# A change to a kernel

A Trainium2 kernel in raw Bass. Each change is traced through the code before it is run; then its result is given, and at the end why.

## The inputs

From the reference program:

~~~python
kernel_name = 'mk_gps_d1_gnn_r32_6d92fe'
~~~

The reference program's inputs, by name, type and shape:

~~~text
x: float32 [625, 1024]
src: int32 [10000]
dst: int32 [10000]
L0_gnn_W: float32 [4, 1024, 256]
L0_gnn_a_l: float32 [4, 256]
L0_gnn_a_r: float32 [4, 256]
L0_mix_w_qkv: float32 [1024, 3072]
L0_mix_w_o: float32 [1024, 1024]
L0_ffn_weight: float32 [1024, 1024]
L0_ffn_bias: float32 [1024]
~~~

## The kernel

This version passes the check below. Parts that the changes do not touch are left out, as marked.

~~~python
import concourse.bass as bass
from concourse import mybir
from contextlib import ExitStack
def gps_layer(nc, x, edges, a_lr, weights, ffn_weights, bias, out):
    f32, f32r, bf16 = mybir.dt.float32, mybir.dt.float32r, mybir.dt.bfloat16
    f16, i16, i32, fp8 = mybir.dt.float16, mybir.dt.int16, mybir.dt.int32, mybir.dt.float8e4
    ALU, ACT = mybir.AluOpType, mybir.ActivationFunctionType
    AX = mybir.AxisListType
    ds = bass.ds
    N, D = x.shape
    P = 125
    NT = N // P
    KT = D // 128
    HEADS, F = 4, 256
    CH = 512
    DK, PAIR = 64, 128
    NPAIR = D // PAIR
    HP = NPAIR // 2
    E = edges.shape[1]
    ET = E // P
    QUAD = 4
    assert NT * P == N and ET * P == E
    SPART = (N + 2) // 3
    NB = NT * 3
    UT = 2
    USLOTS = UT * 128
    UNITS = (E + NB * (USLOTS - 1)) // USLOTS
    TILES = UNITS * UT
    ULOAD = 4
    UPAD = (UNITS + ULOAD - 1) // ULOAD * ULOAD
    BATCH, TWO = 8, 2
    BG = BATCH // TWO
    NROUTE = ET // BATCH
    NOH = (TILES + BATCH - 1) // BATCH
    RSLOTS = 4
    OHSLOTS = 10
    CODE0 = 1024
    assert CODE0 + P * SPART < 0x7C00 and 2 * SPART <= 512 and NT == 5 and ET % BATCH == 0
    MAGIC = 12582912.0
    NEG = -1.0e38
    NEG_FLOOR = -4.0e37
    SLOPE, LN_EPS, DEN_EPS = 0.2, 1e-5, 1e-6
    Z_CH, KV_CH = 2, 4
    N1 = N // 2 // 2 * 2
    HALVES = [(slice(0, N1), slice(0, N1)), (slice(N1 - N % 2, N), slice(N1, N))]
    ELS = 4
    RQ = (Z_CH + KV_CH) * KT
    ZU = Z_CH * KT
    UPS = 2 * NT
    NU = D // CH * KT
    FABS = 8
    DLOW = QUAD + 3
    ctx = ExitStack()
    with ctx:
        base = (nc.sbuf_base + 31) // 32 * 32
        AREA = 60480
        RAW, WHI, WLO = 126016, 134208, 142400
        KVO, CNT, MSK, ELB, GAT = 150592, 154752, 161024, 167296, 172320
        PHI, TERN, TMP, FRAW, IOTA, END = 174752, 184992, 193184, 203424, 207520, 209472
        ctx.enter_context(nc.sbuf_tensor("arena", [128, END], mybir.dt.uint8))
        def at(name, shape, dtype, offset):
            return nc.alloc_sbuf_tensor_at(name, shape, dtype, offset=base + offset)
        def sb(name, shape, dtype=f32):
            return ctx.enter_context(nc.sbuf_tensor(name, shape, dtype))
# ... lines 65 to 67 left out
        z_parts = at("z_parts", [P, 4, NT, CH], f32r, AREA)
        z_hi, z_lo = [z_parts[:, 0], z_parts[:, 3]], [z_parts[:, 1], z_parts[:, 2]]
        k_sb = at("k_sb", [P, NT, CH], f32, AREA + 40960)
        v_sb = at("v_sb", [P, NT, HP, 2, DK + 1], f32, AREA + 51200)
# ... lines 72 to 90 left out
        HOME = AREA + 61696
# ... lines 92 to 100 left out
        OH_AT = [o + 5376 * i for o in (AREA + 30720, CNT) for i in range(5)]
# ... lines 102 to 121 left out
        quant_rows = at("quant_rows", [P, 2, D], bf16, AREA)
        junk = [at("junk", [P, ELS, F], f32, AREA + 30720 + 5 * 5376), at("junk_late", [P, ELS, F], f32, FRAW)]
        centred = at("centred", [P, NT, D], f32, RAW)
        f_raw = at("f_raw", [128, 2, CH], f32, FRAW)
        f_more = at("f_more", [128, FABS - 2, CH], f32, GAT)
        above = at("above", [128, 2, CH], fp8, IOTA)
        bias_sb = at("bias_sb", [P, D], f32, PHI)
        quant_t = at("quant_t", [128, 2, KT, 128], bf16, PHI + 4096)
        tmp = at("tmp", [P, NT, CH], f32, TMP)
        rows = at("rows", [P, 2, D], f32, TMP)
        ident = sb("ident", [128, 128])
        ident_bf = at("ident_bf", [128, 128], bf16, AREA + 8192)
        ones = sb("ones", [128, 128])
        zeros = sb("zeros", [P, CH], f16)
        bn = sb("bn", [P, 4, 6])
        mv = sb("mv", [P, 2])
        ln = sb("ln", [P, NT, 9])
        elr = sb("elr", [P, NT, 2 * HEADS])
        sm = sb("sm", [P, UPS, 6])
        ssum = sb("ssum", [P, UPS])
        rsum = sb("rsum", [P, UPS])
        den = sb("den", [P, 2, 2 * NPAIR])
        amax = sb("amax", [P, NT])
        extremes = sb("extremes", [P, NT, 6])
        abs_sum = sb("abs_sum", [128, NU + 1])
        scales = sb("scales", [128, 8])
        ps = ctx.enter_context(nc.psum_tensor("ps", [128, 8, 512], f32))
        pt_ps = ps[:, 5:8, :].rearrange("p b (c q) -> p (b c) q", q=128)
        AGG = 7
        def sem(name):
            return ctx.enter_context(nc.semaphore(name))
        edges_in, alr_in, alr_late_in, bias_in = sem("edges_in"), sem("alr_in"), sem("alr_late_in"), sem("bias_in")
        act_hi_in = sem("act_hi_in")
        x_in = [sem(f"x_in{t}") for t in range(NT)]
        raw_in = [sem(f"raw_in{s}") for s in range(QUAD)]
        f_in = [sem(f"f_in{s}") for s in range(2)]
        consts = sem("consts")
        zeros_in = sem("zeros_in")
        kv_zero = sem("kv_zero")
        edge, masks, totals, ranked = sem("edge"), sem("masks"), sem("totals"), sem("ranked")
        routes, route_used = sem("routes"), sem("route_used")
        slots, count_out = sem("slots"), sem("count_out")
        cols_p, cols_ps, cols_ready = sem("cols_p"), sem("cols_ps"), sem("cols_ready")
        oh_ready, oh_used = sem("oh_ready"), sem("oh_used")
        count_done = sem("count_done")
        bank_free = sem("bank_free")
        ln_s, ln_r, ln_std = sem("ln_s"), sem("ln_r"), sem("ln_std")
        row_mid, row_ready, row_t = sem("row_mid"), sem("row_ready"), sem("row_t")
        act_ready = sem("act_ready")
        up = sem("up")
        w_hi_ready, w_ready = sem("w_hi_ready"), sem("w_ready")
        w_lo_z, w_neg = sem("w_lo_z"), sem("w_neg")
        lo_in = [sem(f"lo_in{s}") for s in range(QUAD)]
        abs_in = [sem(f"abs_in{s}") for s in range(FABS)]
        buckets_in = sem("buckets_in")
        w_used = sem("w_used")
        proj_done = sem("proj_done")
        z_hi_ready, z_used = sem("z_hi_ready"), sem("z_used")
        el = sem("el")
        diag_ready = sem("diag_ready")
        el_ps, el_free = sem("el_ps"), sem("el_free")
        st = sem("st")
        exps = sem("exps")
        pr = sem("pr")
        pt_done, pt_hi_ready, pt_ready = sem("pt_done"), sem("pt_hi_ready"), sem("pt_ready")
        agg_done, agg_free = sem("agg_done"), sem("agg_free")
        rs = sem("rs")
        k_min, k_exp, k_ready = sem("k_min"), sem("k_exp"), sem("k_ready")
        q_done, q_min, q_exp, q_ready = sem("q_done"), sem("q_min"), sem("q_exp"), sem("q_ready")
        ones_v, kv_done, kv_free = sem("ones_v"), sem("kv_done"), sem("kv_free")
        f_abs, fscale, fs_ps = sem("f_abs"), sem("fscale"), sem("fs_ps")
        f_above, f_tern = sem("f_above"), sem("f_tern")
        num_done, at_den, at_rec, attn_ready = sem("num_done"), sem("at_den"), sem("at_rec"), sem("attn_ready")
        attn_t, attn_hi, attn_lo = sem("attn_t"), sem("attn_hi"), sem("attn_lo")
        wo_done, x1, centred_in = sem("wo_done"), sem("x1"), sem("centred_in")
        ln_b, ln_p = sem("ln_b"), sem("ln_p")
        gm, gm_ps = sem("gm"), sem("gm_ps")
        held, quant, rounded = sem("held"), sem("quant"), sem("rounded")
        quant_ps, quant_ready = sem("quant_ps"), sem("quant_ready")
        biased, ffn_done, y_ready, stored = sem("biased"), sem("ffn_done"), sem("y_ready"), sem("stored")
        LNB = 10
        PARTS = [(0, CH), (CH, D)]
        LAST_PARTS = [(0, CH), (CH, CH + CH // 2), (CH + CH // 2, D)]
        NUNIT = HEADS * NT
        UNIT_STEPS = [5, 6, 7, 9, 10, 11, 12, 13, 14, 15]
        PHI_UNIT = UNIT_STEPS.index(KT + 1)
        EL_STEP = 1
        def unit(u):
            return u // NT, u % NT
        def abs_home(u):
            return f_raw[:, u % FABS, :] if u % FABS < 2 else f_more[:, u % FABS - 2, :]
        def lo_count(n):
            return n // QUAD - (0 if n % QUAD >= DLOW % QUAD else 1)
        def row_ps(t, b):
            return ps[:, (5, 3)[t % 2] + b, :].rearrange("p (c q) -> p c q", q=128)[:, :, :P]
        def stream_q(i):
            return RQ + i if i < QUAD else RQ + QUAD + 2 * (i - QUAD) + 1
        def stream_o(i):
            return RQ + QUAD + 2 * i if i < NU - QUAD else RQ + NU + i
        NSTREAM = RQ + 2 * NU
        EARLY = RQ + QUAD
        PB = [3, 3, 2]
        def parts_of(t):
            return LAST_PARTS if t == NT - 1 else PARTS
        def part_bank(t, i):
            return 2 * (t % 2) + i
        def quant_bank(b):
            return ps[:, 6 + b, :256].bitcast(bf16)
        block = ctx.enter_context(nc.Block())
        @block.sync
        def _(sp):
            CUTS = [(0, P // 16 * 16), (P // 16 * 16, P)]
            for lo, hi in CUTS:
                sp.dma_start(edge_i[lo:hi, :, :], edges.rearrange("a (p t) -> p a t", p=P)[lo:hi, :, :])\
                  .then_inc(edges_in, 16)
            for t in range(NT):
# ... lines 238 to 242 left out
            def load_quad(q, split=False):
                for s in range(QUAD):
                    if not split:
                        sp.wait_ge(w_ready, q * QUAD + (s + 1 - QUAD))
                    elif isinstance(q, int) and (q - 1) * QUAD + s < DLOW:
                        sp.wait_ge(w_lo_z, s + 1)
                    else:
                        sp.wait_ge(w_neg, q * QUAD + (s + 1 - QUAD - DLOW))
                    sp.dma_start(w_raw[:, s, :], weights[ds(q * QUAD + s, 1)].rearrange("a p n -> p (a n)"))\
                      .then_inc(raw_in[s], 16)
            def load_abs(u):
                sp.dma_start(abs_home(u), ffn_weights[u]).then_inc(abs_in[u % FABS], 16)
# ... lines 255 to 259 left out
                             bass.AP(a_lr.tensor, 0, [[0, hi - lo], [D, 2], [1, CH]])).then_inc(alr_in, 16)
                sp.dma_start(alr_last[lo:hi, :], bass.AP(a_lr.tensor, 2 * D - F, [[0, hi - lo], [1, F]])).then_inc(alr_in, 16)
            QA = EARLY // QUAD + 1
            load_quad(2, split=True)
            for u in range(FABS, NU):
                sp.wait_ge(f_abs, u - FABS + 1)
                load_abs(u)
            with sp.Fori(3, QA) as q:
                load_quad(q, split=True)
            for s in range(2):
                sp.wait_ge(el_ps, 2 * 2)
                sp.dma_start(f_raw[:, s, :], ffn_weights[s]).then_inc(f_in[s], 16)
            with sp.Fori(QA, NSTREAM // QUAD) as q:
                load_quad(q)
                for s in range(2):
                    u = q * 2 + (s + 2 - 2 * QA)
                    sp.wait_ge(f_tern, u - 1)
                    sp.dma_start(f_raw[:, s, :], ffn_weights[ds(u, 1)].rearrange("a p n -> p (a n)"))\
                      .then_inc(f_in[s], 16)
            for u in range(2 + 2 * (NSTREAM // QUAD - QA), NU):
                sp.wait_ge(f_tern, u - 1)
                sp.dma_start(f_raw[:, u % 2, :], ffn_weights[u]).then_inc(f_in[u % 2], 16)
            sp.wait_ge(q_done, 1)
            for lo, hi in CUTS:
                sp.dma_start(bias_sb[lo:hi, :], bass.AP(bias.tensor, 0, [[0, hi - lo], [1, D]])).then_inc(bias_in, 16)
            for t in range(NT):
                for i, (lo, hi) in enumerate(parts_of(t)):
                    sp.wait_ge(y_ready, 2 * t + i + 1)
                    for r0, r1 in CUTS:
                        sp.dma_start(out[t * P + r0:t * P + r1, lo:hi], x_sb[r0:r1, t, lo:hi]).then_inc(stored, 16)
            sp.wait_ge(stored, 2 * 16 * (2 * NT + 1))
        @block.gpsimd
        def _(pool):
            pool.memset(zeros[:], 0.0).then_inc(zeros_in, 1)
            pool.iota(count_iota[:], [[1, SPART], [0, TWO]], base=0, channel_multiplier=0,
                      allow_small_or_imprecise_dtypes=True).then_inc(consts, 1)
            pool.memset(ones[:], 1.0).then_inc(consts, 1)
            pool.memset(ones_h[:], 1.0).then_inc(consts, 1)
            pool.memset(ident[:], 0.0).then_inc(consts, 1)
            pool.wait_ge(consts, 4)
            pool.affine_select(out=ident[:], in_=ident[:], compare_op=ALU.not_equal, fill=1.0, base=0,
                               pattern=[[-1, 128]], channel_multiplier=1).then_inc(consts, 1)
            pool.affine_select(out=below[:], in_=ones_h[:], compare_op=ALU.is_gt, fill=0.0, base=0,
                               pattern=[[1, P]], channel_multiplier=-1).then_inc(consts, 1)
            pool.iota(unit_no[:], [[0, 1]], base=0, channel_multiplier=1,
                      allow_small_or_imprecise_dtypes=True).then_inc(consts, 1)
            pool.memset(hops[:, 0:NB - 1:2], float(SPART)).then_inc(consts, 1)
            pool.memset(hops[:, 1:NB - 1:2], float(512 - SPART)).then_inc(consts, 1)
            pool.memset(hops[:, NB - 1:NB], 0.0).then_inc(consts, 1)
            def lo_quad(q):
                for s in range(QUAD):
                    pool.wait_ge(w_hi_ready, q * QUAD + (s + 1))
                    pool.tensor_tensor(w_lo[:, s, :], w_raw[:, s, :], w_hi[:, s, :].bitcast(f32),
                                       ALU.subtract).then_inc(w_ready, 1)
            lo_quad(0)
            pool.memset(kv_blocks[:], 0.0).then_inc(kv_zero, 1)
            for n in range(DLOW, EARLY):
                pool.wait_ge(w_neg, n + 1 - DLOW)
                pool.dma_start(w_lo[:, n % QUAD, :], weights[n], accum_op=ALU.add).then_inc(lo_in[n % QUAD], 16)
            pool.wait_ge(w_neg, EARLY - DLOW)
            pool.sem_inc(w_ready, EARLY - QUAD)
            def lo_q(i):
                pool.wait_ge(w_hi_ready, stream_q(i) + 1)
                pool.tensor_tensor(w_lo[:, i % QUAD, :], w_raw[:, stream_q(i) % QUAD, :],
                                   w_hi[:, i % QUAD, :].bitcast(f32), ALU.subtract).then_inc(w_ready, 1)
            def lo_o(i):
                c, k = i // KT, i % KT
                pool.wait_ge(w_hi_ready, stream_o(i) + 1)
                pool.tensor_tensor(wo_lo[:, k, c * CH:(c + 1) * CH], w_raw[:, stream_o(i) % QUAD, :],
                                   wo_hi[:, k, c * CH:(c + 1) * CH].bitcast(f32),
                                   ALU.subtract).then_inc(w_ready, 1)
            for i in range(NU):
                lo_o(i)
                if i + QUAD < NU:
                    lo_q(i + QUAD)
            pool.wait_ge(bias_in, 2 * 16)
            for t in range(NT):
                pool.wait_ge(centred_in, t + 1)
                if t == NT - 1:
                    pool.wait_ge(quant, 4)
                for lo in range(0, D, D // 4):
                    sl = slice(lo, lo + D // 4)
                    pool.tensor_tensor(x_sb[:, t, sl], x_sb[:, t, sl], bias_sb[:, sl], ALU.add).then_inc(biased, 1)
        @block.scalar
        def _(act):
            def hi_unit(slot):
                act.activation(w_hi[:, slot, :], w_raw[:, slot, :], ACT.Copy).then_inc(w_hi_ready, 1)
            def row(t):
                if t >= 2:
                    act.wait_ge(row_t, 2 * (t - 1))
                act.wait_ge(ln_r, 5 * (t + 1))
                act.activation(rows[:, t % 2, :], x_sb[:, t, :], ACT.Identity, bias=ln[:, t, 8:9], scale=ln[:, t, 6:7])\
                   .then_inc(row_ready, 1)
            def root(t):
                act.wait_ge(ln_s, 5 * t + 5)
                act.activation(ln[:, t, 1:2], ln[:, t, 0:1], ACT.Sqrt).then_inc(ln_std, 1)
            def split_rows(t):
                for b in range(2):
                    act.wait_ge(row_t, 2 * t + b + 1)
                    act.activation(act_hi[:, 4 * b:4 * b + 4, t * P:(t + 1) * P], row_ps(t, b),
                                   ACT.Copy).then_inc(act_hi_in, 1)
            def abs_of(u):
                act.wait_ge(abs_in[u % FABS], 16 * (u // FABS + 1))
                act.activation(abs_home(u), abs_home(u), ACT.Abs, accum_out=abs_sum[:, u:u + 1]).then_inc(f_abs, 1)
            def first_hi(s):
                act.wait_ge(raw_in[s], 16)
                hi_unit(s)
            root(0)
            row(0)
            first_hi(0)
            root(1)
            split_rows(0)
            first_hi(1)
            row(1)
            root(2)
            first_hi(2)
            split_rows(1)
            first_hi(3)
            row(2)
            root(3)
            split_rows(2)
            row(3)
            root(4)
            split_rows(3)
            row(4)
            split_rows(4)
            for u in range(2):
                abs_of(u)
            def step_split(ci, k, q):
                s = k % QUAD
                act.wait_ge(raw_in[s], q * 16 + 16)
                if k < KT - 1:
                    act.wait_ge(w_used, ci * (KT - 1) + (k + 1))
                else:
                    act.wait_ge(proj_done, ci * NT + NT)
                hi_unit(s)
                if not isinstance(ci, int) or ci * KT + k + QUAD >= DLOW:
                    act.activation(w_lo[:, s, :], w_raw[:, s, :], ACT.Copy, scale=-1.0).then_inc(w_neg, 1)
            def split_z(c, sources):
                for nt in range(NT):
                    act.wait_ge(bank_free, c * NT + (nt + 1))
                    act.activation(z_hi[c][:, nt, :], sources[:, nt, :], ACT.Copy).then_inc(z_hi_ready, 1)
            for k in range(KT - 1):
                step_split(0, k, k // QUAD + 1)
                for u in ((), (), (), (2, 3), (4,), (5, 6), (7,))[k]:
                    abs_of(u)
            for nt in range(NT):
                act.wait_ge(proj_done, nt + 1)
                act.wait_ge(z_used, nt + 1)
                act.activation(tmp[:, nt, :], ps[:P, nt, :], ACT.Copy).then_inc(bank_free, 1)
            step_split(0, KT - 1, 2)
            abs_of(8)
            for k in range(KT - 1):
                if k == QUAD:
                    act.wait_ge(route_used, NROUTE)
                    split_z(0, tmp)
                step_split(1, k, 2 + (k // QUAD + 1))
                for u in ((9, 10), (11, 12), (13, 14), (15,), (), (), ())[k]:
                    abs_of(u)
            z_late = z_lo[1].bitcast(f32)
            for nt in range(NT):
                act.wait_ge(proj_done, NT + (nt + 1))
                act.activation(z_late[:, nt, :], ps[:P, nt, :], ACT.Copy).then_inc(bank_free, 1)
            step_split(1, KT - 1, 4)
            act.wait_ge(count_done, 8)
            for nt in range(NT):
                act.activation(counts[:, nt, :2 * SPART], ps[:P, nt, :2 * SPART], ACT.Copy).then_inc(count_out, 1)
            for b in range(3):
                n = min(2, NT - 2 * b)
                act.activation(counts[:, 2 * b:2 * b + n, 2 * SPART:],
                               ps[:P, NT + b, :n * SPART].rearrange("p (n s) -> p n s", s=SPART)[:, :, :N - 2 * SPART],
                               ACT.Copy).then_inc(count_out, 1)
            act.dma_start(alr_late[:, :2, :], bass.AP(a_lr.tensor, CH, [[0, P], [F, 2], [1, F]])).then_inc(alr_late_in, 16)
            act.dma_start(alr_late[:, 2, :], bass.AP(a_lr.tensor, D + CH, [[0, P], [1, F]])).then_inc(alr_late_in, 16)
            split_z(1, z_late)
            def copy_k(j):
                for nt in range(NT):
                    act.wait_ge(proj_done, (j * 2 + Z_CH) * NT + (nt + 1))
                    act.wait_ge(k_ready, j * NT + (nt + 1))
                    act.activation(tmp[:, nt, :], ps[:P, nt, :], ACT.Copy).then_inc(bank_free, 1)
            def exp_k(j):
                for nt in range(NT):
                    act.wait_ge(k_min, j * NT + (nt + 1))
                    act.activation(k_sb[:, nt, :], k_sb[:, nt, :], ACT.Exp).then_inc(k_exp, 1)
            def exps_of(u, un):
                b = u % 2
                act.wait_ge(st, un * 6 + 6)
                act.wait_ge(pr, un * 2 + 1)
                act.activation(exp_a[:], score[:, b, :], ACT.Exp, bias=sm[:, u, 2:3]).then_inc(exps, 1)
                act.activation(exp_b[:], score[:, b, :], ACT.Exp, bias=sm[:, u, 3:4], scale=SLOPE).then_inc(exps, 1)
            with act.Fori(0, 2) as j:
                for g in range(2 * KT):
                    if g == EL_STEP + 1:
                        act.wait_ge(el_ps, j * 2 + 2)
                        for a in range(2):
                            act.activation(el_rows[:, a, :].rearrange("p (c q) -> p c q", q=P),
                                           pt_ps[:P, a * NT:(a + 1) * NT, :P], ACT.Copy).then_inc(el_free, 1)
                        exps_of(0, j * UPS)
                    if g in UNIT_STEPS:
                        u = UNIT_STEPS.index(g)
                        act.wait_ge(pt_done, j * UPS + (u + 1))
                        act.wait_ge(agg_done, j * UPS + (u + 1))
                        act.activation(pt_hi[:], pt_ps[:P, 0:NT, :P], ACT.Copy).then_inc(pt_hi_ready, 1)
                        if u + 1 < UPS:
                            exps_of(u + 1, j * UPS + (u + 1))
                    if g == KT - 1:
                        copy_k(j)
                    elif g == 2 * KT - 1:
                        for nt in range(NT):
                            act.wait_ge(proj_done, (j * 2 + (Z_CH + 1)) * NT + (nt + 1))
                            act.wait_ge(ones_v, 1)
                            act.wait_ge(kv_done, j * 2 + 1)
                            act.activation(v_sb[:, nt, :, :, 0:DK],
                                           ps[:P, nt, :].rearrange("p (r h f) -> p r h f", h=2, f=DK),
                                           ACT.Copy).then_inc(bank_free, 1)
                    ci = j * 2 + (Z_CH + g // KT)
                    step_split(ci, g % KT, ci * 2 + (g % KT // QUAD + 1))
                    if g == KT - 1:
                        exp_k(j)
            def hi_at(dst, pos):
                act.wait_ge(raw_in[pos % QUAD], 16 * (pos // QUAD + 1))
                act.activation(dst, w_raw[:, pos % QUAD, :], ACT.Copy).then_inc(w_hi_ready, 1)
            def hi_q(i):
                if i + QUAD < NU:
                    if i % 2 == 0:
                        act.wait_ge(w_used, (Z_CH + KV_CH) * (KT - 1) + i // 2 + 1)
                    else:
                        act.wait_ge(q_done, i + 1)
                    hi_at(w_hi[:, i % QUAD, :], stream_q(i + QUAD))
            def exp_q(r):
                for h, (_, kept) in enumerate(HALVES):
                    act.wait_ge(q_min, 2 * r + h + 1)
                    act.activation(q_t[:, r, kept], q_t[:, r, kept], ACT.Exp).then_inc(q_exp, 1)
            def attn_hi_part(t, b):
                act.wait_ge(attn_t, 2 * t + b + 1)
                act.activation(act_hi[:, 4 * b:4 * b + 4, t * P:(t + 1) * P],
                               ps[:, 4 + b, :].rearrange("p (c q) -> p c q", q=128)[:, :, :P],
                               ACT.Copy).then_inc(attn_hi, 1)
            act.wait_ge(agg_done, NUNIT + 1)
            act.wait_ge(kv_done, 2 * 2 + 1)
# ... lines 500 to 506 left out
            def second_ln(t):
                act.wait_ge(ln_b, LNB * t + 2)
                act.activation(ln[:, t, 1:2], ln[:, t, 0:1], ACT.Sqrt).then_inc(ln_std, 1)
                act.wait_ge(ln_b, LNB * t + 5)
                act.activation(centred[:, t, :], x_sb[:, t, :], ACT.Identity, bias=ln[:, t, 7:8]).then_inc(centred_in, 1)
# ... lines 512 to 518 left out
            def round_rows(t, h):
                act.wait_ge(quant, 2 * t + h + 1)
                if t >= 2 and h == 0:
                    act.wait_ge(quant_ps, 2 * (t - 1))
                act.activation(quant_rows[:, t % 2, h * CH:(h + 1) * CH], rows[:, t % 2, h * CH:(h + 1) * CH],
                               ACT.Copy, bias=-MAGIC).then_inc(rounded, 1)
            def copy_quant_t(t, b):
                act.wait_ge(quant_ps, 2 * t + b + 1)
                if t >= 2:
                    act.wait_ge(ffn_done, 2 * (t - 1))
                act.activation(quant_t[:, t % 2, 4 * b:4 * b + 4, :P],
                               quant_bank(b).rearrange("p (c q) -> p c q", q=128)[:, :, :P],
                               ACT.Copy).then_inc(quant_ready, 1)
            act.wait_ge(ln_b, LNB * NT)
            act.activation(ident_bf[:], ident[:], ACT.Copy).then_inc(rounded, 1)
            for h in range(2):
                round_rows(0, h)
# ... lines 536 to 542 left out
        def _(dve):
# ... lines 544 to 580 left out
            def row_sums():
                dve.wait_ge(edge, 10)
                dve.tensor_tensor_scan(upto[:, 1:], member[:], member[:], 0.0, ALU.add, ALU.max).then_inc(edge, 1)
                dve.wait_ge(edge, 11)
                dve.tensor_tensor(row_tot[:], upto[:, ET::ET], upto[:, 0:NB * ET:ET], ALU.subtract).then_inc(masks, 1)
            def codes():
                dve.tensor_scalar(edge_t[:, 7, :], e_dst, float(SPART), float(CODE0), ALU.mult, ALU.add).then_inc(edge, 1)
                dve.wait_ge(edge, 12)
                dve.scalar_tensor_tensor(edge_t[:, 8, :], edge_t[:, 2, :], -float(P * SPART), edge_t[:, 7, :],
                                         ALU.mult, ALU.add).then_inc(edge, 1)
                dve.wait_ge(edge, 13)
                dve.scalar_tensor_tensor(edge_t[:, 9, :], edge_t[:, 3, :], -float(SPART), edge_t[:, 8, :],
                                         ALU.mult, ALU.add).then_inc(edge, 1)
                dve.wait_ge(edge, 14)
                dve.tensor_tensor(edge_v[:], edge_t[:, 9, :], e_src, ALU.add).then_inc(edge, 1)
# ... lines 596 to 633 left out
            def unit_columns():
                dve.wait_ge(consts, 10)
                dve.scalar_tensor_tensor(out=passed[:], in0=bucket[:, 2, :], scalar=unit_no[:], in1=hops[:],
                                         op0=ALU.is_le, op1=ALU.mult, accum_out=unit_at_p[:]).then_inc(cols_p, 1)
            def unit_row():
                dve.wait_ge(cols_ps, 1)
                dve.tensor_copy(unit_col[:], ps[:1, 6, :UPAD]).then_inc(cols_ready, 1)
# ... lines 641 to 644 left out
                def of(t, n):
                    return t[:, BATCH * i:BATCH * (i + 1)].rearrange("p (g o t) -> p g o t", o=1, t=TWO).broadcast_to([P, BG, n, TWO])
                def counted(n):
                    return count_iota[:P, :n, :].rearrange("p (o n) t -> p o n t", o=1).broadcast_to([P, BG, n, TWO])
# ... lines 649 to 664 left out
            def count_onehots(i):
                slot, g = i % OHSLOTS, min(BATCH, TILES - BATCH * i) // TWO
                if i >= OHSLOTS:
                    dve.wait_ge(oh_used, i - OHSLOTS + 1)
                def of(t, n):
                    return t[:, BATCH * i:BATCH * i + TWO * g].rearrange("p (g o t) -> p g o t", o=1, t=TWO).broadcast_to([128, g, n, TWO])
                def counted(n):
                    return count_iota[:, :n, :].rearrange("p (o n) t -> p o n t", o=1).broadcast_to([128, g, n, TWO])
                dve.tensor_tensor(onehot_d[slot][:, :g], counted(P), of(slot_d, P), ALU.is_equal).then_inc(oh_ready, 1)
                dve.tensor_tensor(onehot_s[slot][:, :g], counted(SPART), of(slot_s, SPART), ALU.is_equal).then_inc(oh_ready, 1)
            def statistics(t):
                dve.wait_ge(x_in[t], 2 * 16)
                for h in range(2):
                    dve.bn_stats(bn[:, h, :], x_sb[:, t, h * CH:(h + 1) * CH]).then_inc(ln_s, 1)
                dve.wait_ge(ln_s, 5 * t + 2)
                dve.bn_aggr(mv[:], bn[:, :2, :].rearrange("p a b -> p (a b)")).then_inc(ln_s, 1)
                dve.wait_ge(ln_s, 5 * t + 3)
                dve.tensor_scalar(ln[:, t, 0:1], mv[:, 1:2], LN_EPS, None, ALU.add).then_inc(ln_s, 1)
                dve.tensor_scalar(ln[:, t, 7:8], mv[:, 0:1], -1.0, None, ALU.mult).then_inc(ln_s, 1)
            def root(t):
                dve.wait_ge(ln_std, t + 1)
                for i in range(4):
                    rstd_step(i, ln[:, t, :], ln_r, 5 * t)
                dve.wait_ge(ln_r, 5 * t + 4)
                dve.tensor_scalar(ln[:, t, 8:9], ln[:, t, 7:8], ln[:, t, 6:7], None, ALU.mult).then_inc(ln_r, 1)
            def split_lo(t):
                for b in range(2):
                    sl = (slice(None), slice(4 * b, 4 * b + 4), slice(t * P, (t + 1) * P))
                    dve.wait_ge(act_hi_in, 2 * t + b + 1)
                    dve.tensor_tensor(act_lo[sl], row_ps(t, b), act_hi[sl].bitcast(f32), ALU.subtract).then_inc(act_ready, 1)
            def weight_lo(n):
                dve.wait_ge(w_hi_ready, n + 1)
                dve.tensor_tensor(w_lo[:, n % QUAD, :], w_raw[:, n % QUAD, :], w_hi[:, n % QUAD, :].bitcast(f32),
                                  ALU.subtract).then_inc(w_lo_z, 1)
# ... lines 699 to 718 left out
            weight_lo(5)
            place_sums()
            unit_columns()
            weight_lo(6)
            dve.wait_ge(row_t, 2 * NT)
            dve.sem_inc(z_used, NT)
            dve.wait_ge(edge, 15)
            dve.wait_ge(ranked, 16)
            dve.wait_ge(consts, 6)
            for i in range(NROUTE):
                route_onehots(i)
                if i == 2:
                    unit_row()
            z_late = z_lo[1].bitcast(f32)
            def z_dots(c, nt, heads=(0, 1)):
                src = (tmp, z_late)[c]
                for a in heads:
                    for side in range(2):
                        if a == 0 and side == 0:
                            dve.wait_ge(bank_free, c * NT + (nt + 1))
                            dve.wait_ge(el, (c * NT + nt) * ELS + 1)
                        col = side * HEADS + 2 * c + a
                        dve.scalar_tensor_tensor(
                            out=junk[c][:, 2 * a + side, :], in0=src[:, nt, a * F:(a + 1) * F], scalar=1.0,
                            in1=alr[c][2 * side + a], op0=ALU.mult, op1=ALU.mult,
                            accum_out=elr[:, nt, col:col + 1]).then_inc(el, 1)
            def z_low(c, nt):
                dve.wait_ge(el, (c * NT + nt) * ELS + (ELS + 1))
                dve.wait_ge(z_hi_ready, c * NT + (nt + 1))
                dve.tensor_tensor(z_lo[c][:, nt, :], (tmp, z_late)[c][:, nt, :], z_hi[c][:, nt, :].bitcast(f32),
                                  ALU.subtract).then_inc(z_used, 1)
            def diagonals(j):
                for a in range(2):
                    if j > 0:
                        dve.wait_ge(el_ps, a + 1)
                    col = 2 * j + a
                    dve.tensor_tensor(diag[:, a, :, :],
                                      ident[:P, :P].rearrange("p (a q) -> p a q", a=1).broadcast_to([P, NT, P]),
                                      elr[:, :, col:col + 1].broadcast_to([P, NT, P]), ALU.mult).then_inc(diag_ready, 1)
            def scale_of():
                dve.wait_ge(fs_ps, 1)
                dve.tensor_scalar(scales[:, 0:1], ps[:, 7, 0:1], 1.0 / (D * D), None, ALU.mult).then_inc(fscale, 1)
                dve.wait_ge(fscale, 2)
                dve.tensor_scalar(scales[:, 1:2], scales[:, 0:1], 0.5, None, ALU.mult).then_inc(fscale, 1)
                dve.tensor_scalar(scales[:, 2:3], scales[:, 0:1], -0.5, None, ALU.mult).then_inc(fscale, 1)
                dve.wait_ge(fscale, 4)
            dve.wait_ge(alr_in, 2 * 2 * 16)
            dve.sem_inc(el, 1)
            z_dots(0, 0)
            decode()
            dve.wait_ge(f_abs, NU)
            dve.reduce_sum(abs_sum[:, NU:NU + 1], abs_sum[:, :NU], axis=AX.X).then_inc(fscale, 1)
            for i in range(7):
                count_onehots(i)
            scale_of()
            for i in range(7, OHSLOTS):
                count_onehots(i)
            z_low(0, 0)
            for nt in range(1, 3):
                z_dots(0, nt)
                z_low(0, nt)
            for i in range(OHSLOTS, NOH):
                count_onehots(i)
            for nt in range(3, NT):
                z_dots(0, nt)
                z_low(0, nt)
            diagonals(0)
            dve.wait_ge(count_out, 8)
            dve.tensor_scalar(no_edge[:], counts[:], 0.0, NEG, ALU.is_equal, ALU.mult).then_inc(up, 1)
            dve.wait_ge(el, NT * ELS + 1)
            dve.sem_inc(k_ready, NT)
            dve.memset(v_sb[:, :, :, :, DK:DK + 1], 1.0).then_inc(ones_v, 1)
            dve.sem_inc(pr, 1)
            def phi_min(j, nt):
                dve.wait_ge(bank_free, (j * 2 + Z_CH) * NT + (nt + 1))
                dve.tensor_scalar(k_sb[:, nt, :], tmp[:, nt, :], 0.0, None, ALU.min).then_inc(k_min, 1)
            def phi_end(j, nt):
                dve.wait_ge(k_exp, j * NT + (nt + 1))
                dve.scalar_tensor_tensor(k_sb[:, nt, :], tmp[:, nt, :], 1.0, k_sb[:, nt, :],
                                         ALU.add, ALU.max).then_inc(k_ready, 1)
            def scores(u, j):
                a, dt = unit(u)
                un = j * UPS + u
                er = sm[:, u, 5:6]
                s0 = un * 6
                dve.tensor_scalar(er, elr[:, dt, ds(j * 2 + (HEADS + a), 1)], 0.0, None, ALU.add).then_inc(st, 1)
                dve.tensor_tensor_reduce(
                    out=score[:, u % 2, :], in0=no_edge[:, dt, :N],
                    in1=el_rows[:, a, :], scale=1.0, scalar=2 * NEG,
                    op0=ALU.add, op1=ALU.max, accum_out=sm[:, u, 0:1]).then_inc(st, 1)
                dve.wait_ge(st, s0 + 2)
                dve.tensor_scalar(sm[:, u, 1:2], sm[:, u, 0:1], er, NEG_FLOOR, ALU.add, ALU.max).then_inc(st, 1)
                dve.wait_ge(st, s0 + 3)
                dve.scalar_tensor_tensor(sm[:, u, 4:5], sm[:, u, 1:2], SLOPE, sm[:, u, 1:2],
                                         ALU.mult, ALU.max).then_inc(st, 1)
                dve.wait_ge(st, s0 + 4)
                dve.tensor_tensor(sm[:, u, 2:3], er, sm[:, u, 4:5], ALU.subtract).then_inc(st, 1)
                dve.scalar_tensor_tensor(sm[:, u, 3:4], er, SLOPE, sm[:, u, 4:5],
                                         ALU.mult, ALU.subtract).then_inc(st, 1)
            def probs(u, j):
                a, dt = unit(u)
                un = j * UPS + u
                dve.wait_ge(exps, un * 2 + 2)
                dve.tensor_tensor(exp_a[:], exp_a[:], exp_b[:], ALU.max).then_inc(pr, 1)
                dve.wait_ge(pr, un * 2 + 2)
                dve.tensor_tensor_reduce(out=prob[:, u % 2, :], in0=exp_a[:], in1=counts[:, dt, :N], scale=1.0,
                                         scalar=0.0, op0=ALU.mult, op1=ALU.add,
                                         accum_out=ssum[:, u:u + 1]).then_inc(pr, 1)
            def take(u, j):
                un = j * UPS + u
                dve.wait_ge(pt_hi_ready, un + 1)
                dve.tensor_tensor(pt_lo[:], pt_ps[:P, 0:NT, :P], pt_hi[:].bitcast(f32),
                                  ALU.subtract).then_inc(pt_ready, 1)
            def add_gat(u, j):
                a, dt = unit(u)
                un = j * UPS + u
                dve.tensor_scalar(rsum[:, u:u + 1], ssum[:, u:u + 1], 1e-30, None, ALU.max).then_inc(rs, 1)
                dve.wait_ge(rs, un * 2 + 1)
                dve.reciprocal(rsum[:, u:u + 1], rsum[:, u:u + 1]).then_inc(rs, 1)
                dve.wait_ge(rs, un * 2 + 2)
                dve.wait_ge(agg_done, un + 2)
                cols = ds(j * 2 * F + a * F, F)
                dve.scalar_tensor_tensor(x_sb[:, dt, cols], ps[:P, AGG, :F], rsum[:, u:u + 1],
                                         x_sb[:, dt, cols], ALU.mult, ALU.add).then_inc(agg_free, 1)
            for j in range(2):
# ... lines 844 to 851 left out
                else:
                    for nt in range(NT):
                        z_low(1, nt)
                for u in range(UPS):
                    if u == PHI_UNIT:
# ... lines 857 to 869 left out
                if j == 0:
                    for nt, a in late:
                        z_dots(1, nt, [a])
                    dve.wait_ge(el, Z_CH * NT * ELS + 1)
                    diagonals(1)
                for b in range(2):
# ... lines 876 to 883 left out
            def ternary(u):
                b, c, k = u % 2, u // KT, u % KT
                dve.wait_ge(f_in[b], 16 * (u // 2 + 1))
                if u >= 2:
                    dve.wait_ge(f_tern, u - 1)
                dve.tensor_scalar(above[:, b, :], f_raw[:, b, :], scales[:, 1:2], None, ALU.is_gt,
                                  saturate=False).then_inc(f_above, 1)
                dve.wait_ge(f_above, u + 1)
                dve.scalar_tensor_tensor(tern[:, k, c * CH:(c + 1) * CH], f_raw[:, b, :], scales[:, 2:3],
                                         above[:, b, :], ALU.is_lt, ALU.subtract,
                                         saturate=False).then_inc(f_tern, 1)
# ... lines 895 to 911 left out
            def num_of(b):
                return ps[:P, 7 - b, :PB[b] * (PAIR + 2)].rearrange("p (r f) -> p r f", f=PAIR + 2)
            def den_of(t, b):
                return den[:, t % 2, 6 * b:6 * b + 2 * PB[b]].rearrange("p (r h) -> p r h", h=2)
            def attn_split(t, b):
                dve.wait_ge(attn_hi, 2 * t + b + 1)
                sl = (slice(None), slice(4 * b, 4 * b + 4), slice(t * P, (t + 1) * P))
                dve.tensor_tensor(act_lo[sl], ps[:, 4 + b, :].rearrange("p (c q) -> p c q", q=128)[:, :, :P],
                                  act_hi[sl].bitcast(f32), ALU.subtract).then_inc(attn_lo, 1)
            def q_ps(r, h):
                cols, kept = HALVES[h]
                return ps[:, 2 * (r % 2) + h, kept.start - cols.start:kept.stop - cols.start]
# ... lines 924 to 941 left out
            def minimum(t, i):
                lo, hi = parts_of(t)[i]
                dve.tensor_reduce(extremes[:, t, 2 * i + 1:2 * i + 2], x_sb[:, t, lo:hi], axis=AX.X,
                                  op=ALU.min).then_inc(x1, 1)
            def second_ln(t):
# ... lines 947 to 949 left out
                for i, (lo, hi) in enumerate(parts):
                    p = 2 * t + i
                    dve.wait_ge(wo_done, p + 1)
                    dve.tensor_tensor_reduce(out=x_sb[:, t, lo:hi], in0=ps[:P, part_bank(t, i), :hi - lo],
                                             in1=x_sb[:, t, lo:hi], scale=1.0, scalar=-3.0e38,
                                             op0=ALU.add, op1=ALU.max,
                                             accum_out=extremes[:, t, 2 * i:2 * i + 1]).then_inc(x1, 1)
# ... lines 957 to 1018 left out
            def finish(t):
                dve.wait_ge(biased, 4 * (t + 1))
                for i, (lo, hi) in enumerate(parts_of(t)):
                    dve.wait_ge(ffn_done, 2 * t + i + 1)
                    dve.scalar_tensor_tensor(x_sb[:, t, lo:hi], ps[:P, part_bank(t, i), :hi - lo],
                                             scales[:P, 5:6], x_sb[:, t, lo:hi],
                                             ALU.mult, ALU.add).then_inc(y_ready, 1)
# ... lines 1026 to 1038 left out
        def _(pe):
            def three_pass(dst, a, b, first, last):
                pe.matmul(dst, a[0], b[0], start=first, stop=False)
                pe.matmul(dst, a[0], b[1], start=False, stop=False)
                return pe.matmul(dst, a[1], b[0], start=False, stop=last)
            def keep_clock(n, bank=5):
                for _ in range(n):
                    pe.matmul(ps[:P, bank, :], zeros[:, :P], zeros[:], start=True, stop=True)
            def row_transposes(t):
                pe.wait_ge(row_ready, t + 1)
                for b in range(2):
                    if t >= 2:
                        pe.wait_ge(act_ready, 2 * (t - 2) + b + 1)
                    for c in range(4):
                        last = pe.transpose(row_ps(t, b)[:, c, :],
                                            rows[:, t % 2, (4 * b + c) * 128:(4 * b + c + 1) * 128], ident[:P, :P])
                    last.then_inc(row_t, 1)
            def route(i):
                slot = i % RSLOTS
                pe.wait_ge(routes, 3 * i + 3)
                for j in range(BATCH):
                    g, t = j // TWO, j % TWO
                    last = pe.matmul(ps[:, 7, :TILES], route_p[:, slot, g, :, t], route_c[:, slot, g, :, t],
                                     start=i == 0 and j == 0, stop=i == NROUTE - 1 and j == BATCH - 1)
                last.then_inc(route_used, 1)
            def load_units(g):
                return nc.values_load_multi_w_load_instructions(
                    unit_col[0:1, ULOAD * g:ULOAD * (g + 1)], engines=[mybir.EngineType.PE],
                    min_val=0, max_val=7 * 512 + SPART,
                    skip_runtime_bounds_check_because="the last bucket's hop is zero")[1]
# ... lines 1069 to 1071 left out
            def first_steps(nt, ks=range(QUAD)):
                pe.wait_ge(act_ready, 2 * nt + 1)
                rws = slice(nt * P, (nt + 1) * P)
                for k in ks:
                    if nt == 0:
                        pe.wait_ge(w_ready, k + 1)
                    last = three_pass(ps[:P, nt, :], (act_hi[:, k, rws], act_lo[:, k, rws]),
                                      (w_hi[:, k, :], w_lo[:, k, :]), k == 0, False)
                    if nt == NT - 1:
                        last.then_inc(w_used, 1)
# ... lines 1082 to 1125 left out
                    pe.wait_ge(fscale, 1)
                    pe.wait_ge(slots, 1)
                    pe.matmul(ps[:, 7, 0:1], ones[:], abs_sum[:, NU:NU + 1], start=True, stop=True).then_inc(fs_ps, 1)
                if k > 0:
                    unit_at += load_units(k - 1)
            flat = ps[:P].rearrange("p b n -> p (b n)")
            for b in (5, 6, 7, 0, 1, 2, 3, 4):
                if b == 7:
                    pe.wait_ge(fscale, 2)
                elif b < NT:
                    pe.wait_ge(bank_free, NT + b + 1)
                pe.matmul(ps[:P, b, :2 * SPART], zeros[:, :P], zeros[:, :2 * SPART], start=True, stop=False)
            for u in range(UNITS):
                if u % ULOAD == 0 and u // ULOAD >= KT - 1:
                    unit_at += load_units(u // ULOAD)
                for i in range(u * UT, (u + 1) * UT):
                    if i % BATCH == 0:
                        pe.wait_ge(oh_ready, 2 * (i // BATCH) + 2)
                    slot, g, t = i // BATCH % OHSLOTS, i % BATCH // TWO, i % TWO
                    last = pe.matmul(flat[:, ds(unit_at[u], SPART)], onehot_d[slot][:, g, :, t], onehot_s[slot][:, g, :, t],
                                     start=False, stop=False)
                    if i % BATCH == BATCH - 1:
                        last.then_inc(oh_used, 1)
                unit_at[u] = None
            for b in range(8):
                pe.matmul(ps[:P, b, :2], zeros[:, :P], zeros[:, :2], start=False, stop=True).then_inc(count_done, 1)
            pe.sem_inc(kv_done, 1)
            pe.sem_inc(agg_done, 1)
            pe.sem_inc(agg_free, 1)
            pe.sem_inc(kv_free, 1)
            with pe.Fori(0, 2) as j:
                for g in range(2 * KT):
                    u = UNIT_STEPS.index(g) if g in UNIT_STEPS else None
                    if u is not None:
                        a, dt = unit(u)
                        un = j * UPS + u
                        pe.wait_ge(pr, un * 2 + 3)
                        for s in range(NT):
                            last = pe.transpose(pt_ps[:P, s, :P], prob[:, u % 2, s * P:(s + 1) * P], ident[:P, :P])
                        last.then_inc(pt_done, 1)
                    ci = j * 2 + (Z_CH + g // KT)
                    step(ci, g % KT, ci * KT + (g % KT + 1), g % QUAD, j * (2 * KT // QUAD) + lo_count(Z_CH * KT + g))
                    if g == EL_STEP:
                        pe.wait_ge(count_out, 8)
                        for a in range(2):
                            pe.wait_ge(diag_ready, j * 2 + (a + 1))
                            if a == 0:
                                pe.wait_ge(kv_free, j * 8 + 1)
                            else:
                                pe.wait_ge(agg_free, j * UPS + 1)
                                pe.wait_ge(fscale, 2)
                            for s in range(NT):
                                last = pe.matmul(pt_ps[:P, a * NT + s, :P], ones[:P, :P], diag[:, a, s, :],
                                                 start=True, stop=True)
                            last.then_inc(el_ps, 1)
                    if u is not None:
                        pe.wait_ge(pt_ready, un + 1)
                        pe.wait_ge(agg_free, un + 1)
                        for s in range(NT):
                            high, low = [z_parts[:, i, s, a * F:(a + 1) * F].rearrange("p o f -> p (o f)")
                                         for i in (ds(j * 3, 1), ds(j + 1, 1))]
                            last = three_pass(ps[:P, AGG, :F], (pt_hi[:, s, :], pt_lo[:, s, :]),
                                              (high, low), s == 0, s == NT - 1)
                        last.then_inc(agg_done, 1)
                pe.wait_ge(bank_free, (j * 2 + (Z_CH + 1)) * NT + NT)
                pe.wait_ge(k_ready, j * NT + 2 * NT)
                for b in range(2):
                    for r in range(2):
                        pr_ = 2 * b + r
                        for nt in range(NT):
                            for h in range(2):
                                col = pr_ * PAIR + h * DK
                                last = pe.matmul(ps[h * DK:(h + 1) * DK, 5 + b, r * (DK + 1):(r + 1) * (DK + 1)],
                                                 k_sb[:, nt, col:col + DK], v_sb[:, nt, pr_, h, :],
                                                 start=nt == 0, stop=nt == NT - 1)
                    last.then_inc(kv_done, 1)
            def numerator(t, b):
                if t > 0 and b < 2:
                    pe.wait_ge(attn_ready, 6 * t)
                elif t > 0:
                    pe.wait_ge(attn_lo, 2 * t)
                for r in range(3 * b, 3 * b + PB[b]):
                    if t == 0:
                        pe.wait_ge(q_ready, 2 * r + 1)
                    elif t == 1 and r == 0:
                        pe.wait_ge(q_ready, 2 * NPAIR)
                    i = r - 3 * b
                    last = pe.matmul(ps[:P, 7 - b, i * (PAIR + 2):(i + 1) * (PAIR + 2)],
                                     q_t[:, r, t * P:(t + 1) * P], kv_blocks[:, r, :], start=True, stop=True)
                last.then_inc(num_done, 1)
            def attn_transposes(t, b):
                pe.wait_ge(attn_ready, 6 * t + 4 + 2 * b)
                if t > 0:
                    pe.wait_ge(attn_lo, 2 * t - 1 + b)
                for c in range(4):
                    last = pe.transpose(ps[:, 4 + b, c * 128:c * 128 + P],
                                        rows[:, t % 2, (4 * b + c) * 128:(4 * b + c + 1) * 128], ident[:P, :P])
                last.then_inc(attn_t, 1)
            for i in range(NU):
                r, slot = i // 2, i % QUAD
                if i < QUAD:
                    pe.wait_ge(w_hi_ready, stream_q(i) + 1)
                    pe.wait_ge(lo_in[slot], 16 * lo_count(stream_q(i)))
                else:
                    pe.wait_ge(w_ready, stream_q(i) + 1)
                for c in range(4):
                    k = 4 * (i % 2) + c
                    blk = slice(c * 128, (c + 1) * 128)
                    for h, (cols, _) in enumerate(HALVES):
                        if k == 0 and r >= 2:
                            pe.wait_ge(q_ready, 2 * (r - 2) + h + 1)
                        last = three_pass(ps[:, 2 * (r % 2) + h, :cols.stop - cols.start],
                                          (w_hi[:, slot, blk], w_lo[:, slot, blk]),
                                          (act_hi[:, k, cols], act_lo[:, k, cols]), k == 0, k == KT - 1)
                        if k == KT - 1:
# ... lines 1241 to 1298 left out
            def quant_transposes(t, b):
                pe.wait_ge(rounded, 1 + 2 * t + b + 1)
                if t > 0:
                    pe.wait_ge(quant_ready, 2 * (t - 1) + b + 1)
                for c in range(4):
                    last = pe.transpose(quant_bank(b)[:, c * 128:c * 128 + P],
                                        quant_rows[:, t % 2, (4 * b + c) * 128:(4 * b + c + 1) * 128],
                                        ident_bf[:P, :P])
                last.then_inc(quant_ps, 1)
# ... lines 1308 to 1336 left out
def _units(w):
    rows, cols = w.shape
    return w.reshape(rows // 128, 128, cols // 512, 512).transpose(2, 0, 1, 3).reshape(-1, 128, 512)
# ... lines 1340 to 1360 left out
def kernel(x, src, dst, L0_gnn_W, L0_gnn_a_l, L0_gnn_a_r, L0_mix_w_qkv, L0_mix_w_o, L0_ffn_weight, L0_ffn_bias):
# ... lines 1362 to 1370 left out
    args = [nc.dram_tensor(k, v.shape, mybir.dt.from_np(v.dtype), kind="ExternalInput").ap()
            for k, v in arrays.items()]
    out = nc.dram_tensor("out_0", x.shape, mybir.dt.float32, kind="ExternalOutput").ap()
# ... lines 1374 to 1377 left out
~~~

## The check

Each version is built for the chip and then run in the instruction-level simulator with its race detector on. The run must end, and the outputs must be finite and agree with the reference within bounds. A version can fail by a data race, a semaphore race, a deadlock, NaN or inf, wrong values, a read of memory that it has not written, or a refusal by the build. The simulator fills memory that was never written with NaN and refuses most reads of bytes that still belong to an earlier tile. The race detector takes semaphore waits and drains, with what follows from them, as order. Queue order serves between TensorE's matmuls and transposes, except in the row-tile case below; on another engine it does not order a compute instruction's write after an earlier compute instruction's read, whatever the distance. It also counts as data races, when nothing orders them, two engines on one PSUM bank and 32-partition quadrant, reads included; two matmuls from different row tiles of one tiling mode into one bank and quadrant; and two Pool instructions in which different Q7 cores both read or both write the same 16 partitions, the cores being counted from each operand's start partition. A wait on an engine's compute instruction covers its earlier compute instructions. Most reads of SBUF or PSUM bytes last written under another tensor's name are refused, padding included.

## Change 1, to the kernel above

~~~diff
--- before.py
+++ after.py
@@ -177,6 +177,7 @@
         w_used = sem("w_used")
         proj_done = sem("proj_done")
         z_hi_ready, z_used = sem("z_hi_ready"), sem("z_used")
+        z_neg, z_lo_in = sem("z_neg"), sem("z_lo_in")
         el = sem("el")
         diag_ready = sem("diag_ready")
         el_ps, el_free = sem("el_ps"), sem("el_free")
@@ -314,6 +315,10 @@
             lo_quad(0)
             pool.memset(kv_blocks[:], 0.0).then_inc(kv_zero, 1)
             for n in range(DLOW, EARLY):
+                if n == Z_CH * KT:
+                    for nt in range(NT):
+                        pool.wait_ge(z_neg, nt + 1)
+                        pool.dma_start(z_lo[0][:, nt, :], tmp[:, nt, :], accum_op=ALU.add).then_inc(z_lo_in, 16)
                 pool.wait_ge(w_neg, n + 1 - DLOW)
                 pool.dma_start(w_lo[:, n % QUAD, :], weights[n], accum_op=ALU.add).then_inc(lo_in[n % QUAD], 16)
             pool.wait_ge(w_neg, EARLY - DLOW)
@@ -399,6 +404,8 @@
                 for nt in range(NT):
                     act.wait_ge(bank_free, c * NT + (nt + 1))
                     act.activation(z_hi[c][:, nt, :], sources[:, nt, :], ACT.Copy).then_inc(z_hi_ready, 1)
+                    if c == 0:
+                        act.activation(z_lo[c][:, nt, :], sources[:, nt, :], ACT.Copy, scale=-1.0).then_inc(z_neg, 1)
             for k in range(KT - 1):
                 step_split(0, k, k // QUAD + 1)
                 for u in ((), (), (), (2, 3), (4,), (5, 6), (7,))[k]:
@@ -436,6 +443,7 @@
                 for nt in range(NT):
                     act.wait_ge(proj_done, (j * 2 + Z_CH) * NT + (nt + 1))
                     act.wait_ge(k_ready, j * NT + (nt + 1))
+                    act.wait_ge(z_lo_in, 16 * NT)
                     act.activation(tmp[:, nt, :], ps[:P, nt, :], ACT.Copy).then_inc(bank_free, 1)
             def exp_k(j):
                 for nt in range(NT):
@@ -773,15 +781,12 @@
             scale_of()
             for i in range(7, OHSLOTS):
                 count_onehots(i)
-            z_low(0, 0)
             for nt in range(1, 3):
                 z_dots(0, nt)
-                z_low(0, nt)
             for i in range(OHSLOTS, NOH):
                 count_onehots(i)
             for nt in range(3, NT):
                 z_dots(0, nt)
-                z_low(0, nt)
             diagonals(0)
             dve.wait_ge(count_out, 8)
             dve.tensor_scalar(no_edge[:], counts[:], 0.0, NEG, ALU.is_equal, ALU.mult).then_inc(up, 1)
@@ -1180,6 +1185,8 @@
                             last.then_inc(el_ps, 1)
                     if u is not None:
                         pe.wait_ge(pt_ready, un + 1)
+                        if u == 0:
+                            pe.wait_ge(z_lo_in, 16 * NT)
                         pe.wait_ge(agg_free, un + 1)
                         for s in range(NT):
                             high, low = [z_parts[:, i, s, a * F:(a + 1) * F].rearrange("p o f -> p (o f)")
~~~

### Trace

1. Hunks, in order.
- Hunk 1 adds semaphores `z_neg` and `z_lo_in`.
- Hunk 2 (Pool): at `n == Z_CH * KT`, five waits on `z_neg` and five accumulating DMAs from `tmp[:, nt, :]` into `z_lo[0][:, nt, :]`, each +16 on `z_lo_in`.
- Hunk 3 (ACT): in `split_z`, for `c == 0`, a second activation writes minus the rounded source to `z_lo[0]` and raises `z_neg`.
- Hunk 4 (ACT): `copy_k` waits for `z_lo_in` at 16*NT before overwriting `tmp`.
- Hunk 5 (DVE): all `z_low(0, nt)` calls go, and with them five `z_used` increments and the waits on `z_hi_ready` 1..5.
- Hunk 6 (PE): before the first aggregation of each `j`, a wait for `z_lo_in` at 80.

2. Numbers. `NT == 5`, P=125, N=625, SPART=209. With `act_hi` taking two groups of four 128-blocks, KT=8 and D=1024. RQ=(2+4)*8=48, EARLY=52, DLOW=7. The new Pool block runs at n=16.

3. Can Pool and ACT wait on each other? Pool reaches n=16 after issuing n=7..15. For n=15 it needs `w_neg` at 9. ACT raises `w_neg` for unit number `ci*8+k+4 >= 7`: `step_split(0,3)` gives number 7, and `step_split(1,3)` gives number 15, the ninth. ACT then meets `if k == QUAD`, waits for `route_used`, runs `split_z(0, tmp)`, and only then runs `step_split(1, 4)`, number 16. So all five `z_neg` precede the tenth `w_neg`, the same order Pool expects. ACT in `split_z(0)` waits only for `route_used` and `bank_free`, both there before; neither needs a DMA of n>=16. No cycle.

4. Do later `lo_in` values shift? Weight DMAs keep their order and their own semaphores. `lo_count` is untouched. The five new DMAs only delay n=16 onward.

5. Is the split right in value? ACT Copy into float32r with scale -1 gives -hi; the DMA adds `tmp`, giving tmp-hi, which is what `z_low` computed. The weights use the same arithmetic in `step_split` plus `pool.dma_start(w_lo..., accum_op=ALU.add)`. Values agree.

6. Is the DMA legal? It is issued from GpSimd; the Trainium skill's DMA page ties both accumulation and casting to SWDGE, and counts a float32r destination as a cast. Source and destination are SBUF, both [125, 512], with partitions in dim 0 and 2048 contiguous bytes per partition. Each destination element is named once. Legal.

7. Does the accumulate see the ACT write? `pool.wait_ge(z_neg, nt + 1)` stands before each issue. For nt=0 the value is 1, for nt=2 it is 3, for nt=4 it is 5; one activation raises each. The five DMAs write disjoint slices, so their mutual disorder is harmless.

8. Can the shared semaphore mislead? Five DMAs add at most 80. Every wait is for `16 * NT` = 80, the entire total, so no partial count can pass it. This closes the page's warning on two DMAs sharing a semaphore. Both are in Fori bodies where 80 stays reached for j=1, and nothing clears it.

9. Are the PE reads ordered? For j=0 the low index is `ds(j+1,1)` = part 1, which is `z_lo[0]`. The wait at u==0 stands before the first matmul; units u=1..9 follow on PE. `z_hi[0]` was earlier covered through DVE's `z_hi_ready` waits and `pt_ready`. Now `z_neg` at 5 covers ACT's earlier `z_hi` writes, Pool holds that before its last DMA, and `z_lo_in` 80 carries it to PE. For j=1, `z_low(1, nt)` remains, with `z_hi_ready` at 6..10, unchanged because hi increments are unchanged.

10. Who may overwrite `tmp` too early? ACT reads it twice per nt, DMA reads it once, DVE reads it in `z_dots(0, nt)`. The next printed writer is `copy_k(0)`. `z_lo_in` 80 covers the DMA reads and, through `z_neg` 5, ACT's own reads, which matters since queue order does not serve for a write after a read there. DVE's reads are covered by `k_ready`, raised after `dve.wait_ge(el, NT * ELS + 1)`. Closed for both.

11. Does losing five `z_used` increments starve a waiter? The printed waiter is ACT's `act.wait_ge(z_used, nt + 1)`, highest value 5, served by `dve.sem_inc(z_used, NT)`. No printed wait asks for 6 or more. The body of `step` is left out, so nothing is claimed of it.

12. `z_dots` after removal: `el` values 4*nt+1 come from the previous group and the initial `sem_inc(el, 1)`; `junk[0]` reuse is held by the same wait. `z_low` never raised `el`.

13. What lies beneath `z_lo[0]`? Each part is 5*2048 = 10240 bytes, so it spans AREA+10240 to AREA+20480. One-hot slots start at AREA+30720, `junk[0]` at AREA+57600, HOME at AREA+61696: no overlap. The route one-hots and edge buffers have addresses in lines left out. Before, this part was first written by DVE after `decode()` and ten `count_onehots`; now ACT may write it once `route_used` reaches NROUTE, while DVE may still be in `decode()`. PE reads of routes are covered by that wait, and DVE's writes before them through `routes`. Scratch of `decode` in this range would be exposed, but its placement is not printed.

14. Does that hold for what `count_onehots(10..)` reads? The old code wrote nt 0..2 of `z_lo[0]` before them, so `slot_d` and `slot_s` cannot lie in those slices. The same goes for `alr[0]`, read by `z_dots(0, 3)` afterwards. The last two slices stay unproven.

15. Later users of the area: the tail of ACT waits for `agg_done` at `NUNIT + 1`, after the PE reads, which follow the DMAs. Nothing lands late.

16. Weighing: counts, values, legality and reuse of `tmp` close on printed lines. The riskiest new access is ACT's earlier write of `z_lo[0]`; `act.wait_ge(route_used, NROUTE)` orders it after the routing, with unprinted `decode` scratch as the residual doubt, which would show as a data race. The forecast is a pass.

Verdict before the run: it passes the check (chance of passing: 70 in 100).

### Result

The version failed with a data race.

~~~text
RaceCondition: Single-core race (core 0)
READ(elr) without proper synchronization with prior op WRITE(elr) which is DVE instruction #196, but this READ is only synchronized with DVE instructions through #195.
Prior Instruction I-1691 : DVE TensorScalarPtr wait:S[el]>=17 out=[dt.float32@junk_123_set:[[1024, 125], [1, 256]], dt.float32@elr_set+32:[[40, 125], [1, 1]]] in=[dt.float32@tmp_131_set+2048:[[2560, 125], [1, 256]], 1, dt.float32@alr_first_81_set:[[1024, 125], [1, 256]]] op0=AluOpType.mult reverse0=False op1=AluOpType.mult reverse1=False apply_transpose=False is_tensor_scalar_addr=False is_scalar_tensor_tensor=True is_tensor_tensor_scan=False negate_second_output=False  update:S[el]++1
Current Instruction I-1695 : DVE TensorTensor out=[dt.float32@diag_121_set:[[1250, 125], [1, 625]]] in=[dt.float32@ident_set:[[128, 125], [0, 5], [1, 125]], dt.float32@elr_set:[[40, 125], [8, 5], [0, 125]]] op=AluOpType.mult  update:S[diag_ready]++1
~~~

## Trying a fix

The message says that DVE's `diag` write reads `elr` while that engine's instruction #196, a dot that waits for `el` at 17 and writes `elr` element 32, is not covered; the order reaches only #195. With 8 columns per tile, element 32 is `nt` 4, column 0, so #196 is the first dot of `z_dots(0, NT - 1)`. `diagonals(0)` reads all `NT` tiles of columns 0 and 1, and for `j` 0 it has no wait. Before the change `z_low(0, 4)` stood between them, with a wait for `el` at (4*4)+5 = 21. The deleted `z_low(0, nt)` of the last loop took that wait away, and the printed wait for `NT * ELS + 1` comes too late. A repair can supply 21 before the first `diag` write. Placed there, it also precedes the `no_edge` write; `diagonals(1)` has its wait already.

~~~diff
--- before.py
+++ after.py
@@ -788,4 +788,5 @@
             for nt in range(3, NT):
                 z_dots(0, nt)
+            dve.wait_ge(el, NT * ELS + 1)
             diagonals(0)
             dve.wait_ge(count_out, 8)
~~~

The seed of 1 and twenty dots bring `el` to exactly 21, all raised by earlier DVE instructions, so the new wait covers every `elr` column and cannot deadlock. Each earlier `z_dots(0, nt)` still waits for its predecessor. The remaining risk is a second fault hidden by the first: scratch in left-out lines under ACT's earlier write of `z_lo[0]`, or a left-out wait that leaned on `z_used`. That risk looks modest, so a pass is likely. Chance of passing: 83 in 100.

The patched version passed the check.

The run confirms that the wait for 21 before `diagonals(0)` closes the race, and shows no second fault behind it; the patched version was not run on a chip. The patch cures the fault and keeps the whole change. The forecast's "every `elr` column" is too wide: at 21 columns 0, 1, 4 and 5 are covered, and `z_dots(1, nt)` writes the rest later. Moving the later wait up would serve too.

## Why change 1 failed

The deciding rule, in the message and on the Trainium skill's VectorE page: DVE queue order does not make a read after write safe. Before the change, the opening wait of `z_low` protected every DVE instruction after it, `diagonals(0)` included. That page also measured that one intervening DVE op removes the staleness; here three dots lie between I-1691 and I-1695, so harm on a chip is unclear (not run).

The trace in hindsight. Step 12 is where the fault slipped by. It says `z_low` "never raised `el`", which is true, but it never asks who relied on `z_low` waiting on `el`. It checked only `z_dots` and the reuse of `junk[0]`. Step 1 made this easy to miss: it listed the lost `z_used` increments and `z_hi_ready` waits and left out the five `el` waits.

No step visited `diagonals(0)`, which the diff shows as the line directly after the last removal. Its body prints `if j > 0:` before its only wait and reads `elr[:, :, col:col + 1]`, all NT rows. With the highest `el` wait left before it at 17, the gap of four increments was countable.

Step 10 quotes `dve.wait_ge(el, NT * ELS + 1)` correctly for `tmp`, but that line follows `diagonals(0)` and cannot protect it. Step 16 placed the residual doubt on `decode` scratch, which the message does not mention and the passing run of the patched version did not bear out. The 9 for `w_neg` in step 3 and the 80 for `z_lo_in` in step 8 hold.

To carry over. When a change deletes a DVE helper that begins with waits, list each wait with its value. Then check that each later instruction that relied on such a wait still has one reaching the last write it depends on, since DVE order alone does not cover a read after write.
